# Final-row normalization and the hand-over of the last attention row to the residual adds

A Trainium2 kernel in raw Bass, reviewed for correctness before it was run.

## The reference

~~~python
import numpy as np
import jax
import jax.numpy as jnp
def _softmax(x, axis=-1):
    return jax.nn.softmax(x, axis=axis)
def _gelu(x):
    return jax.nn.gelu(x, approximate=True)
def _silu(x):
    return jax.nn.silu(x)
def _sigmoid(x):
    return jax.nn.sigmoid(x)
def _layernorm(x, axis=-1, eps=1e-05):
    m = jnp.mean(x, axis=axis, keepdims=True)
    v = jnp.var(x, axis=axis, keepdims=True)
    return (x - m) / jnp.sqrt(v + eps)
def _scatter_add(tgt, idx, src, axis=0):
    return tgt.at[idx].add(src)
def _segment_sum(src, seg, n):
    return jax.ops.segment_sum(src, seg, n)
kernel_name = 'mk_xattn_seq_d1_seqx_r2_4e2fd5'
def setup_inputs(seed: int=0):
    np.random.seed(seed)
    _w = jnp.asarray
    def _rec_inputs():
        import jax
        import jax.numpy as jnp
        _rk = jax.random.key(seed)
        x = 7.22e-05 + 1 * jax.random.normal(jax.random.fold_in(_rk, 1), (32, 512, 512), jnp.float32)
        _lenS = 512 - jax.random.randint(jax.random.fold_in(_rk, 7), (32,), 0, max(1, 512 // 4) + 1, jnp.int32)
        _lenS2 = 512 - jax.random.randint(jax.random.fold_in(_rk, 8), (32,), 0, max(1, 512 // 4) + 1, jnp.int32)
        _ctx_1024P = jax.random.normal(jax.random.fold_in(_rk, 11), (32, 16, 512), jnp.float32)
        _ctx_1024c = jax.random.dirichlet(jax.random.fold_in(_rk, 511), 0.3 * jnp.ones((16,), jnp.float32), (32, 512))
        _ctx_1024t = jnp.einsum('bsk,bkd->bsd', _ctx_1024c, _ctx_1024P)
        _ctx_1024t = _ctx_1024t * jax.lax.rsqrt(jnp.mean(jnp.square(_ctx_1024t)) + 1e-12) * 0.953939
        ctx_1024 = 4.13588e-05 + 0.999923 * (_ctx_1024t + 0.3 * jax.random.normal(jax.random.fold_in(_rk, 611), (32, 512, 512), jnp.float32))
        return (x, ctx_1024)
    x, ctx_1024 = _rec_inputs()
    def _L0_xattn_setup():
        import jax, jax.numpy as jnp
        import numpy as np
        NH = 16
        key = jax.random.key(seed)
        ks = jax.random.split(key, 5)
        B, N, D = (4, 1024, 512)
        return {'tgt': jax.random.normal(ks[0], (B, N, D), dtype=jnp.float32), 'memory': jax.random.normal(ks[1], (B, N, D), dtype=jnp.float32), 'Wq': jax.random.normal(ks[2], (D, D), dtype=jnp.float32) * (1.0 / np.sqrt(D)), 'Wk': jax.random.normal(ks[3], (D, D), dtype=jnp.float32) * (1.0 / np.sqrt(D)), 'Wv': jax.random.normal(ks[4], (D, D), dtype=jnp.float32) * (1.0 / np.sqrt(D))}
    _L0_xattn_all = _L0_xattn_setup()
    _L0_xattn_in = {k: v for k, v in _L0_xattn_all.items() if k in ('Wq', 'Wk', 'Wv')}
    del _L0_xattn_all
    return {'x': x, 'ctx_1024': ctx_1024, 'L0_xattn_Wq': _L0_xattn_in['Wq'], 'L0_xattn_Wk': _L0_xattn_in['Wk'], 'L0_xattn_Wv': _L0_xattn_in['Wv']}
def reference(x, ctx_1024, L0_xattn_Wq, L0_xattn_Wk, L0_xattn_Wv):
    import jax
    import jax.numpy as jnp
    def _L0_xattn_ref(tgt, memory, Wq, Wk, Wv):
        import jax, jax.numpy as jnp
        import numpy as np
        NH = 16
        B, N, D = tgt.shape
        dk = D // NH
        scale = 1.0 / np.sqrt(dk)
        q = (tgt @ Wq.T).reshape(B, N, NH, dk).transpose(0, 2, 1, 3)
        k = (memory @ Wk.T).reshape(B, N, NH, dk).transpose(0, 2, 1, 3)
        v = (memory @ Wv.T).reshape(B, N, NH, dk).transpose(0, 2, 1, 3)
        scores = jnp.einsum('bhqd,bhkd->bhqk', q, k) * scale
        probs = jax.nn.softmax(scores, axis=-1)
        att = jnp.einsum('bhqk,bhkd->bhqd', probs, v)
        att = att.transpose(0, 2, 1, 3).reshape(B, N, D)
        tgt2 = att[0]
        return tgt + tgt2
    x = _L0_xattn_ref(x, ctx_1024, L0_xattn_Wq, L0_xattn_Wk, L0_xattn_Wv)
    return x
_drawn_inputs = setup_inputs
def setup_inputs(seed=0):
    import zlib
    import numpy as np
    out = dict(_drawn_inputs(seed))
    spreads = {}
    factors = {}
    for name, (base, spread) in spreads.items():
        noise = np.random.default_rng([zlib.crc32(name.encode()), seed]).standard_normal(out[name].shape)
        drawn = base * np.exp(spread * noise) if base else spread * noise
        out[name] = jnp.asarray(drawn.astype(out[name].dtype))
    for name, factor in factors.items():
        out[name] = (out[name] * factor).astype(out[name].dtype)
    return out
~~~

## The kernel before

This version passed the check below.

~~~python
from contextlib import ExitStack
import concourse.bass as bass
from concourse import mybir
F32 = mybir.dt.float32
F32R = mybir.dt.float32r
ALU = mybir.AluOpType
ACT = mybir.ActivationFunctionType
AX_X = mybir.AxisListType.X
P = 128
HEADS = 16
DK = 32
HPG = P // DK
BPS = 2
ROWS = 2
def cross_attention_add(nc, x, ctx, wq, wk, wv, out):
    B, N, D = x.shape
    T = N // P
    C = D // P
    HG = HEADS // HPG
    GROUPS = B // BPS
    SLOTS = GROUPS + 2
    PAIR = 2
    PAIRS = HEADS // PAIR
    S_BANKS = 4
    PT_BANK, BACK_BANK, ATT_T_BANK = 4, 6, 7
    PT_SLOTS = 6
    WARM_UP, KEEP_UP = 7, 16
    SCALE = float(DK) ** -0.5
    HI, LO = 0, 1
    SIDES = (slice(0, T // 2), slice(T // 2, T))
    PASSES = ((HI, HI), (HI, LO), (LO, HI))
    POOL_GROUPS = (1, 3, 5, 7, 9, 11, 13, 14, 15)
    DVE_GROUPS = (0, 2, 4, 6, 8, 10, 12)
    LAST_HALF = T // ROWS - 1
    FIRST, SECOND, ROW_1, ROW_2, ROW_3 = 1, 2, 3, 4, 5
    HALVED = range(12)
    POOL_HALVED, DVE_HALVED = (1, 3, 5, 7, 9, 11), (0, 2, 4, 6, 8, 10)
    POOL_WHOLE, DVE_WHOLE = (13, 15), (12, 14)
    FRESH = SLOTS - GROUPS
    BY_ROWS = range(FRESH, FRESH + 13)
    ADDED_BY_ROWS, STORED_BY_ROWS = (1, 2, 3, 4, 5, 6, 7, 8), (1, 2, 3, 4)
    LAST_ROW_DVE_GROUPS = (5, 6, 7, 8, 1, 2, 3, 4)
    WHOLE_POOL_GROUPS = (9, 11, 13, 15)
    WHOLE_DVE_GROUPS = (0, 10, 12, 14)
    LAST_STORE_ORDER = (5, 6, 7, 8, 1, 2, 3, 4, 0, 9, 10, 11, 12, 13, 14, 15)
    FIRST_ORDER = (1, 3, 0, 5, 2, 4, 7, 6, 8, 9, 10, 11)
    SECOND_ORDER = (1, 3, 0, 5, 2, 7, 9, 4, 11, 6, 8, 10, 12, 13, 15, 14)
    assert T == 4 and C == 4 and HG == 4 and N == 512 and D == HEADS * DK
    x_rows = x.rearrange("b (j p r) d -> p j b r d", p=P, r=ROWS)
    out_rows = out.rearrange("b (j p r) d -> p j b r d", p=P, r=ROWS)
    with ExitStack() as stack:
        def sb(name, shape, dtype=F32, where=stack):
            return where.enter_context(nc.sbuf_tensor(name, shape, dtype))
        def sem(name):
            return stack.enter_context(nc.semaphore(name))
        WQ_RAW, WK_RAW, CTX_RAW, WV_RAW, WK_T, CTX_T, WV_T = 8, 9, 10, 11, 12, 14, 16
        SPARE, SPARE_HEADS = 13, (6, 7)
        with ExitStack() as early:
            sb("low_slots", [P, WQ_RAW, BPS, ROWS, D], where=early)
            wq_raw = sb("wq_raw", [P, C, D], where=early)
            wk_raw = sb("wk_raw", [P, C, D], where=early)
            ctx_raw = sb("ctx_raw", [P, T, D], where=early)
            wv_raw = sb("wv_raw", [P, C, D], where=early)
            wk_t = sb("wk_t", [P, C, 2, D], F32R, where=early)
            ctx_t = sb("ctx_t", [P, C, 2, N], F32R, where=early)
            wv_t = sb("wv_t", [P, C, 2, D], F32R, where=early)
        slots = sb("slots", [P, SLOTS, BPS, ROWS, D])
        ident = sb("ident", [P, P])
        att_rows = sb("att_rows", [P, ROWS, D])
        att, q_raw = att_rows[:, 0, :], att_rows[:, 1, :]
        x0_t = q_raw.rearrange("p (c n) -> p c n", c=C)
        last_att = att_rows.rearrange("p r d -> p (r d)")
        q_t = sb("q_t", [P, 2, HG, 2, P], F32R)
        wq_t = sb("wq_t", [P, C, D])
        k_t = sb("k_t", [P, HG, 2, N], F32R)
        v = sb("v", [P, T, D])
        probs = sb("probs", [P, 2, N])
        probs_t = sb("probs_t", [P, PT_SLOTS, T, P])
        att_t = sb("att_t", [P, HG, P])
        neg_max = sb("neg_max", [P, HEADS])
        row_sum = sb("row_sum", [P, HEADS])
        recip = sb("recip", [P, HEADS])
        bank = stack.enter_context(nc.psum_tensor("bank", [P, 8, 512], F32))
        att_t_ps = bank[:, ATT_T_BANK, :].rearrange("p (g n) -> p g n", g=HG)
        x0_loaded, wq_loaded, wv_loaded = (sem(n) for n in ("x0_loaded", "wq_loaded", "wv_loaded"))
        ctx_loaded, wk_loaded = ([sem(f"{what}_loaded{n}") for n in range(len(SIDES))] for what in ("ctx", "wk"))
        loaded = [[sem(f"loaded{J}_{g}") for g in range(GROUPS)] for J in range(T // ROWS)]
        row_2_loaded = {g: sem(f"row_2_loaded{g}") for g in BY_ROWS}
        row_2_added = {g: sem(f"row_2_added{g}") for g in ADDED_BY_ROWS}
        added = [sem(f"added{g}") for g in range(GROUPS)]
        stored = [sem(f"stored{g}") for g in range(GROUPS)]
        half_values_done = sem("half_values_done")
        ident_ready, zeros_ready = sem("ident_ready"), sem("zeros_ready")
        bank_filled, dve_evacuated, act_evacuated = sem("bank_filled"), sem("dve_evacuated"), sem("act_evacuated")
        scores_ready, max_ready, exp_ready = sem("scores_ready"), sem("max_ready"), sem("exp_ready")
        transposed, probs_t_ready = sem("transposed"), sem("probs_t_ready")
        att_t_summed, att_t_ready = sem("att_t_summed"), sem("att_t_ready")
        att_back, recip_ready, att_ready, att_ps_ready = (
            sem("att_back"), sem("recip_ready"), sem("att_ready"), sem("att_ps_ready"))
        JOBS = [("ctx_t", 0, 1), ("ctx_t", 1, 2), ("ctx_t", 2, 3), ("ctx_t", 3, 4), ("wk_t", 0, 0), ("wk_t", 1, 6),
                ("wk_t", 2, 5), ("wk_t", 3, 7), ("wq_t", 0, 0), ("wq_t", 1, 6), ("wq_t", 2, 5), ("wq_t", 3, 7),
                ("x0_t", 0, 0), ("k_t", 0, 1), ("k_t", 1, 2), ("k_t", 2, 3), ("k_t", 3, 4), ("wv_t", 0, 6),
                ("q", 0, 5), ("wv_t", 1, 1), ("q_t", 0, 7), ("wv_t", 2, 0), ("x0_t", 1, 4), ("wv_t", 3, 2),
                ("v", 0, 6), ("v", 1, 7), ("v", 2, 6), ("v", 3, 7), ("q", 1, 0), ("q_t", 1, PT_BANK)]
        for j in range(2, T):
            JOBS += [("x0_t", j, ATT_T_BANK), ("q", j, ATT_T_BANK), ("q_t", j, ATT_T_BANK)]
        number = {(what, i): n for n, (what, i, _) in enumerate(JOBS)}
        SPLIT = ("wk_t", "ctx_t", "wv_t", "k_t", "q_t")
        BY_ACT = [what != "v" for what, *_ in JOBS]
        BY_DVE = [what == "v" or what in SPLIT for what, *_ in JOBS]
        def job_bank(what, i):
            return bank[:, JOBS[number[what, i]][-1], :]
        def dest(what, i, half=HI):
            if what == "x0_t":
                return x0_t
            if what == "q":
                return q_raw
            if what == "q_t":
                return q_t[:, i % 2, :, half, :]
            if what == "wq_t":
                return wq_t[:, i, :]
            if what == "wk_t":
                return wk_t[:, i, half, :]
            return {"ctx_t": ctx_t, "wv_t": wv_t, "k_t": k_t}[what][:, i, half, :]
        def as_dest(ps, to):
            return ps.rearrange("p (c n) -> p c n", n=P) if len(to.shape) == 3 else ps
        def emptied(eng, what, i):
            n = number[what, i] + 1
            eng.wait_ge(act_evacuated, sum(BY_ACT[:n]))
            eng.wait_ge(dve_evacuated, sum(BY_DVE[:n]))
        def scores_through(j, h):
            if j == 0:
                return h // HPG + 1
            return HG + (j - 1) * (PAIRS - 1) + (1 if h < HPG else h // PAIR)
        def place_of_probs_t(j, h):
            if j == 0 and h in SPARE_HEADS:
                return slots[:, SPARE, 0, h % ROWS, :].rearrange("p (t n) -> p t n", n=P)
            n = j * HEADS + h
            return probs_t[:, (n if n < SPARE_HEADS[0] else n - len(SPARE_HEADS)) % PT_SLOTS, :, :]
        def whole_slot(g):
            return 16 * (BPS if g == SPARE else 1)
        def slot_of(J, g):
            return (J * GROUPS + g) % SLOTS
        def rows_of(J, g, r, cols=slice(0, D)):
            return slots[:, slot_of(J, g), :, r, cols]
        def cols_of(unit, g):
            if g in HALVED and unit != ROW_1:
                return slice(0, D // 2) if unit == FIRST else slice(D // 2, D)
            return slice(0, D)
        def steps(unit, g):
            return unit if g in HALVED else unit - 1
        block = stack.enter_context(nc.Block())
        @block.sync
        def _(sp):
            def load(J, g):
                sp.dma_start(slots[:, slot_of(J, g), :, :, :], x_rows[:, J, 2 * g:2 * g + 2, :, :]).then_inc(
                    loaded[J][g], 16)
            def load_batch(g, b):
                sp.dma_start(slots[:, g, b, :, :], x_rows[:, 0, BPS * g + b, :, :]).then_inc(loaded[0][g], 16)
            def store(unit, g):
                sp.wait_ge(added[g], steps(unit, g))
                r, cols = unit // ROW_1, cols_of(unit, g)
                sp.dma_start(out_rows[:, 0, 2 * g:2 * g + 2, r, cols], rows_of(0, g, r, cols)).then_inc(stored[g], 16)
            def store_slot(g):
                if g in ADDED_BY_ROWS:
                    sp.wait_ge(row_2_added[g], 1)
                sp.wait_ge(added[g], steps(ROW_1, g) + 1)
                sp.dma_start(out_rows[:, LAST_HALF, 2 * g:2 * g + 2, :, :],
                             slots[:, slot_of(LAST_HALF, g), :, :, :]).then_inc(stored[g], 16)
            def store_last_row(r, g):
                if r == 0:
                    sp.wait_ge(row_2_added[g], 1)
                else:
                    sp.wait_ge(added[g], steps(ROW_1, g) + 1)
                sp.dma_start(out_rows[:, LAST_HALF, 2 * g:2 * g + 2, r, :], rows_of(LAST_HALF, g, r)).then_inc(
                    stored[g], 16)
            def reload_row(r, g):
                old = slot_of(LAST_HALF, g)
                sp.wait_ge(stored[old], steps(SECOND if r == 0 else ROW_1, old) * 16)
                sp.dma_start(rows_of(LAST_HALF, g, r), x_rows[:, LAST_HALF, 2 * g:2 * g + 2, r, :]).then_inc(
                    row_2_loaded[g] if r == 0 else loaded[LAST_HALF][g], 16)
            def reload(g):
                if g in BY_ROWS:
                    reload_row(1, g)
                else:
                    old = slot_of(LAST_HALF, g)
                    sp.wait_ge(stored[old], steps(ROW_1, old) * 16)
                    load(LAST_HALF, g)
            for n, rows in enumerate(SIDES):
                sp.dma_start(ctx_raw[:, rows, :], ctx[0].rearrange("(p t) d -> p t d", p=P)[:, rows, :]).then_inc(
                    ctx_loaded[n], 16)
            for n, rows in enumerate(SIDES):
                sp.dma_start(wk_raw[:, rows, :], wk.rearrange("(p t) d -> p t d", p=P)[:, rows, :]).then_inc(
                    wk_loaded[n], 16)
            sp.dma_start(wq_raw[:, :, :], wq.rearrange("(p t) d -> p t d", p=P)).then_inc(wq_loaded, 16)
            sp.dma_start(slots[:, 0, 0, :, :], x_rows[:, 0, 0, :, :]).then_inc(x0_loaded, 16)
            sp.dma_start(wv_raw[:, :, :], wv.rearrange("(p t) d -> p t d", p=P)).then_inc(wv_loaded, 16)
            sp.dma_start(slots[:, 0, 1, :, :], x_rows[:, 0, 1, :, :]).then_inc(loaded[0][0], 16)
            for g in range(1, GROUPS):
                if g == WQ_RAW:
                    sp.wait_ge(bank_filled, number["wq_t", C - 1] + 1)
                if g == WK_RAW:
                    sp.wait_ge(bank_filled, number["wk_t", C - 1] + 1)
                if g == WV_RAW:
                    sp.wait_ge(bank_filled, number["wv_t", C - 1] + 1)
                if g == WK_T:
                    sp.wait_ge(bank_filled, number["k_t", HG - 1] + 1)
                if g == SPARE:
                    load_batch(g, 1)
                elif g < CTX_T:
                    load(0, g)
            sp.wait_ge(half_values_done, 1)
            load(0, CTX_T)
            load(LAST_HALF, 0)
            sp.wait_ge(bank_filled, number["v", T - 1] + 1)
            load(0, CTX_T + 1)
            load(LAST_HALF, 1)
            sp.wait_ge(att_t_summed, SPARE_HEADS[-1] // HPG + 1)
            load_batch(SPARE, 0)
            LAG, ROW_LAG = 5, 5
            for g in FIRST_ORDER:
                store(FIRST, g)
            for n, g in enumerate(SECOND_ORDER):
                store(SECOND, g)
                if n >= ROW_LAG:
                    reload_row(0, FRESH + SECOND_ORDER[n - ROW_LAG])
            for g in SECOND_ORDER[GROUPS - ROW_LAG:len(BY_ROWS)]:
                reload_row(0, FRESH + g)
            for g in range(GROUPS):
                store(ROW_1, g)
                if g >= LAG:
                    reload(g - LAG + FRESH)
            for g in range(GROUPS - LAG + FRESH, GROUPS):
                reload(g)
            for g in STORED_BY_ROWS:
                store_last_row(0, g)
            for g in LAST_STORE_ORDER:
                if g in STORED_BY_ROWS:
                    store_last_row(1, g)
                else:
                    store_slot(g)
            for g in range(GROUPS):
                sp.wait_ge(stored[g], (steps(ROW_1, g) + (ROWS if g in STORED_BY_ROWS else 1)) * 16)
        @block.gpsimd
        def _(pool):
            nc.gpsimd.memset(ident[:, :], 0.0).then_inc(ident_ready, 1)
            pool.wait_ge(ident_ready, 1)
            nc.gpsimd.affine_select(out=ident[:, :], in_=ident[:, :], compare_op=ALU.not_equal, fill=1.0, base=0,
                                    pattern=[[-1, P]], channel_multiplier=1).then_inc(ident_ready, 1)
            for unit, groups in ((FIRST, POOL_HALVED), (SECOND, POOL_HALVED + POOL_WHOLE), (ROW_1, POOL_GROUPS)):
                pool.wait_ge(att_ready, unit)
                for g in groups:
                    pool.wait_ge(loaded[0][g], whole_slot(g))
                    a = att[:, cols_of(unit, g)]
                    xs = rows_of(0, g, unit // ROW_1, cols_of(unit, g))
                    nc.gpsimd.tensor_tensor(xs, xs, a.unsqueeze(1).to_broadcast([P, BPS, a.shape[1]]),
                                            ALU.add).then_inc(added[g], 1)
            pool.wait_ge(att_ready, ROW_2)
            for g in ADDED_BY_ROWS:
                if g in BY_ROWS:
                    pool.wait_ge(row_2_loaded[g], 16)
                else:
                    pool.wait_ge(loaded[LAST_HALF][g], 16)
                xs = rows_of(LAST_HALF, g, 0)
                nc.gpsimd.tensor_tensor(xs, xs, att.unsqueeze(1).to_broadcast([P, BPS, D]),
                                        ALU.add).then_inc(row_2_added[g], 1)
            pool.wait_ge(att_ready, ROW_3)
            for g in WHOLE_POOL_GROUPS:
                if g in BY_ROWS:
                    pool.wait_ge(row_2_loaded[g], 16)
                pool.wait_ge(loaded[LAST_HALF][g], 16)
                xs = slots[:, slot_of(LAST_HALF, g), :, :, :].rearrange("p b r d -> p b (r d)")
                nc.gpsimd.tensor_tensor(xs, xs, last_att.unsqueeze(1).to_broadcast([P, BPS, ROWS * D]),
                                        ALU.add).then_inc(added[g], 1)
        @block.tensor
        def _(pe):
            mm = nc.tensor.matmul
            raws = {"wq_t": wq_raw, "wk_t": wk_raw, "ctx_t": ctx_raw, "wv_t": wv_raw}
            def bank_free(what, i):
                n = number[what, i]
                users = [m for m in range(n) if JOBS[m][-1] == JOBS[n][-1]]
                if users:
                    emptied(pe, *JOBS[users[-1]][:2])
            def turn(what, i, side=slice(0, T)):
                ps = job_bank(what, i)
                if side.start == 0:
                    bank_free(what, i)
                for m in range(side.start, side.stop):
                    to = ps[:, m::T] if what in ("wq_t", "wk_t", "wv_t") else ps[:, m * P:(m + 1) * P]
                    if what == "x0_t":
                        raw = slots[:, slot_of(i // ROWS, 0), 0, i % ROWS, m * P:(m + 1) * P]
                    elif what == "q_t":
                        raw = q_raw[:, m * P:(m + 1) * P]
                    else:
                        raw = raws[what][:, m, i * P:(i + 1) * P]
                    last = nc.tensor.transpose(to, raw, ident[:, :])
                if side.stop == T:
                    last.then_inc(bank_filled, 1)
            def query_chunk(j, c):
                if c == 0:
                    bank_free("q", j)
                    if j == 1:
                        pe.wait_ge(exp_ready, 3 * HPG + 1)
                    emptied(pe, "x0_t", j)
                last = mm(job_bank("q", j), x0_t[:, c, :], wq_t[:, c, :], start=(c == 0), stop=(c == C - 1))
                if c == C - 1:
                    last.then_inc(bank_filled, 1)
            def raw_queries_out(j):
                pe.wait_ge(act_evacuated, sum(BY_ACT[:number["q", j] + 1]))
            def turn_queries(j):
                raw_queries_out(j)
                if j == 1:
                    pe.wait_ge(probs_t_ready, HEADS - 1)
                turn("q_t", j)
            def keys(c, a, b):
                for what, half in (("wk_t", a), ("ctx_t", b)):
                    if half == HI:
                        pe.wait_ge(act_evacuated, sum(BY_ACT[:number[what, c] + 1]))
                    else:
                        emptied(pe, what, c)
                for g in range(HG):
                    if (c, a, b) == (0, HI, HI):
                        bank_free("k_t", g)
                    last = mm(job_bank("k_t", g), wk_t[:, c, a, g * P:(g + 1) * P], ctx_t[:, c, b, :],
                              start=((c, a, b) == (0, HI, HI)), stop=((c, a, b) == (C - 1, LO, HI)))
                    if (c, a, b) == (C - 1, LO, HI):
                        last.then_inc(bank_filled, 1)
            def value_chunk(t, c):
                if c == 0:
                    bank_free("v", t)
                if t == 0:
                    emptied(pe, "wv_t", c)
                for a, b in PASSES:
                    last = mm(job_bank("v", t), ctx_t[:, c, a, t * P:(t + 1) * P], wv_t[:, c, b, :],
                              start=(c == 0 and (a, b) == PASSES[0]), stop=(c == C - 1 and (a, b) == PASSES[-1]))
                if c == C - 1:
                    last.then_inc(bank_filled, 1)
                if (t, c) == (T - 1, C // 2 - 1):
                    last.then_inc(half_values_done, 1)
            def scores(j, heads_at_once, low_queries_fresh=False):
                for a, b in PASSES:
                    if a == LO and low_queries_fresh:
                        emptied(pe, "q_t", j)
                    for h in heads_at_once:
                        g, rows = h // HPG, slice(h % HPG * DK, (h % HPG + 1) * DK)
                        last = mm(bank[:, h % S_BANKS, :], q_t[rows, j % 2, g, a, :], k_t[rows, g, b, :],
                                  start=((a, b) == PASSES[0]), stop=((a, b) == PASSES[-1]))
                last.then_inc(scores_ready, 1)
            def score_group(j, g):
                if j == 0:
                    emptied(pe, "k_t", g)
                if j * HG + g > 0:
                    pe.wait_ge(exp_ready, j * HEADS + g * HPG)
                if j == 1:
                    pe.wait_ge(act_evacuated, sum(BY_ACT[:number["q_t", 1] + 1]))
                scores(j, range(g * HPG, (g + 1) * HPG), low_queries_fresh=j == 1)
            def score_pair(j, pair):
                pe.wait_ge(exp_ready, j * HEADS + pair * PAIR - PAIR)
                scores(j, range(pair * PAIR, (pair + 1) * PAIR))
            def turn_probs(j, h):
                pe.wait_ge(exp_ready, j * HEADS + h + 1)
                if j * HEADS + h >= 2:
                    pe.wait_ge(probs_t_ready, j * HEADS + h - 1)
                for t in range(T):
                    last = nc.tensor.transpose(bank[:, PT_BANK + h % 2, t * P:(t + 1) * P],
                                               probs[:, h % 2, t * P:(t + 1) * P], ident[:, :])
                last.then_inc(transposed, 1)
            def weigh_values(j, g):
                pe.wait_ge(probs_t_ready, j * HEADS + (g + 1) * HPG)
                if j * HG + g > 0:
                    pe.wait_ge(att_t_ready, j * HG + g)
                for t in range(T):
                    for i in range(HPG):
                        h = g * HPG + i
                        last = mm(att_t_ps[i * DK:(i + 1) * DK, g, :], v[:, t, h * DK:(h + 1) * DK],
                                  place_of_probs_t(j, h)[:, t, :], start=(t == 0), stop=(t == T - 1),
                                  tile_position=(0, i * DK))
                last.then_inc(att_t_summed, 1)
            def turn_back(j, groups=range(HG), before=None):
                pe.wait_ge(att_t_ready, j * HG + groups.stop)
                if before is not None:
                    g = (DVE_WHOLE if before == SECOND else DVE_GROUPS)[-1]
                    pe.wait_ge(added[g], steps(before, g))
                for g in groups:
                    last = nc.tensor.transpose(bank[:, ATT_T_BANK if j == T - 1 else BACK_BANK, g * P:(g + 1) * P],
                                               att_t[:, g, :], ident[:, :])
                last.then_inc(att_back, 1)
            def turn_x0(j):
                if j == ROWS:
                    pe.wait_ge(loaded[LAST_HALF][0], 16)
                turn("x0_t", j)
            def heads(j):
                more = j + 1 < T
                turn_probs(j, 0)
                if j > 1:
                    turn_back(j - 1, before=SECOND + j - 2)
                turn_probs(j, 1)
                score_pair(j, 2)
                turn_probs(j, 2)
                turn_probs(j, 3)
                score_pair(j, 3)
                turn_probs(j, 4)
                turn_probs(j, 5)
                weigh_values(j, 0)
                score_pair(j, 4)
                turn_probs(j, 6)
                if more:
                    pe.wait_ge(att_t_ready, j * HG + 1)
                    query_chunk(j + 1, 0)
                turn_probs(j, 7)
                if more:
                    query_chunk(j + 1, 1)
                score_pair(j, 5)
                turn_probs(j, 8)
                if more:
                    query_chunk(j + 1, 2)
                turn_probs(j, 9)
                if more:
                    query_chunk(j + 1, 3)
                score_pair(j, 6)
                turn_probs(j, 10)
                if more:
                    raw_queries_out(j + 1)
                weigh_values(j, 1)
                turn_probs(j, 11)
                if more:
                    pe.wait_ge(att_t_ready, j * HG + 2)
                    turn_queries(j + 1)
                score_pair(j, 7)
                turn_probs(j, 12)
                turn_probs(j, 13)
                if more:
                    emptied(pe, "q_t", j + 1)
                weigh_values(j, 2)
                turn_probs(j, 14)
                if j + 2 < T:
                    pe.wait_ge(att_t_ready, j * HG + 3)
                    turn_x0(j + 2)
                turn_probs(j, 15)
                if more:
                    score_group(j + 1, 0)
                if j + 2 < T:
                    emptied(pe, "x0_t", j + 2)
                weigh_values(j, 3)
            pe.wait_ge(zeros_ready, 1)
            for _ in range(WARM_UP):
                mm(bank[:, 7, 0:P], att_t[:, 0, :], att_t[:, 0, :], start=True, stop=True)
            pe.wait_ge(ident_ready, 2)
            for n, side in enumerate(SIDES):
                pe.wait_ge(ctx_loaded[n], 16)
                for c in range(C):
                    turn("ctx_t", c, side)
            for n, side in enumerate(SIDES):
                pe.wait_ge(wk_loaded[n], 16)
                for c in range(C):
                    turn("wk_t", c, side)
            keys(0, HI, HI)
            keys(0, HI, LO)
            keys(0, LO, HI)
            keys(1, HI, HI)
            pe.wait_ge(wq_loaded, 16)
            turn("wq_t", 0)
            keys(1, HI, LO)
            keys(1, LO, HI)
            turn("wq_t", 1)
            keys(2, HI, HI)
            keys(2, HI, LO)
            turn("wq_t", 2)
            keys(2, LO, HI)
            turn("wq_t", 3)
            keys(3, HI, HI)
            pe.wait_ge(x0_loaded, 16)
            turn("x0_t", 0)
            keys(3, HI, LO)
            keys(3, LO, HI)
            query_chunk(0, 0)
            query_chunk(0, 1)
            pe.wait_ge(wv_loaded, 16)
            turn("wv_t", 0)
            query_chunk(0, 2)
            query_chunk(0, 3)
            turn("wv_t", 1)
            turn_queries(0)
            turn("wv_t", 2)
            turn("x0_t", 1)
            turn("wv_t", 3)
            for c in range(C):
                value_chunk(0, c)
            emptied(pe, "wv_t", C - 1)
            score_group(0, 0)
            value_chunk(1, 0)
            value_chunk(1, 1)
            turn_probs(0, 0)
            value_chunk(1, 2)
            turn_probs(0, 1)
            value_chunk(1, 3)
            turn_probs(0, 2)
            value_chunk(2, 0)
            turn_probs(0, 3)
            score_group(0, 1)
            value_chunk(2, 1)
            value_chunk(2, 2)
            turn_probs(0, 4)
            value_chunk(2, 3)
            value_chunk(3, 0)
            turn_probs(0, 5)
            value_chunk(3, 1)
            value_chunk(3, 2)
            turn_probs(0, 6)
            score_group(0, 2)
            turn_probs(0, 7)
            value_chunk(3, 3)
            turn_probs(0, 8)
            emptied(pe, "v", T - 1)
            weigh_values(0, 0)
            turn_probs(0, 9)
            weigh_values(0, 1)
            turn_probs(0, 10)
            turn_back(0, range(HG // 2))
            score_group(0, 3)
            turn_probs(0, 11)
            weigh_values(0, 2)
            turn_probs(0, 12)
            turn_probs(0, 13)
            query_chunk(1, 0)
            turn_probs(0, 14)
            query_chunk(1, 1)
            turn_probs(0, 15)
            query_chunk(1, 2)
            query_chunk(1, 3)
            weigh_values(0, 3)
            turn_queries(1)
            turn_back(0, range(HG // 2, HG))
            pe.wait_ge(att_t_ready, HG)
            turn_x0(2)
            score_group(1, 0)
            pe.wait_ge(probs_t_ready, HEADS)
            for _ in range(KEEP_UP):
                nc.tensor.transpose(bank[:, PT_BANK + 1, 0:P], ident[:, :], ident[:, :])
            heads(1)
            heads(2)
            heads(3)
            turn_back(3)
        @block.scalar
        def _(act):
            def empty(what, i):
                act.wait_ge(bank_filled, number[what, i] + 1)
                ps, to = job_bank(what, i), dest(what, i)
                if what == "q":
                    nc.scalar.mul(to, ps, SCALE).then_inc(act_evacuated, 1)
                else:
                    nc.scalar.copy(to, as_dest(ps, to)).then_inc(act_evacuated, 1)
            def exponent(j, h):
                act.wait_ge(max_ready, j * HEADS + h + 1)
                if j * HEADS + h >= 2:
                    act.wait_ge(transposed, j * HEADS + h - 1)
                nc.scalar.activation(probs[:, h % 2, :], bank[:, h % S_BANKS, :], ACT.Exp, bias=neg_max[:, h:h + 1],
                                     scale=1.0, accum_out=row_sum[:, h:h + 1]).then_inc(exp_ready, 1)
            def copy_transposed(j, h):
                act.wait_ge(transposed, j * HEADS + h + 1)
                n, spare = j * HEADS + h, len(SPARE_HEADS)
                before = n - PT_SLOTS - (spare if n < PT_SLOTS + SPARE_HEADS[-1] + 1 else 0)
                if before >= 0:
                    act.wait_ge(att_t_summed, before // HPG + 1)
                nc.scalar.copy(place_of_probs_t(j, h),
                               bank[:, PT_BANK + h % 2, :].rearrange("p (t n) -> p t n", t=T)).then_inc(probs_t_ready, 1)
            def heads(j):
                for h in range(HEADS):
                    exponent(j, h)
                    if h > 0:
                        copy_transposed(j, h - 1)
                    if h == 10 and j + 1 < T:
                        empty("q", j + 1)
                    if h == 12 and j + 1 < T:
                        empty("q_t", j + 1)
                    if h == 15 and j + 2 < T:
                        empty("x0_t", j + 2)
                copy_transposed(j, HEADS - 1)
            for what, i, _ in JOBS[:number["wv_t", C - 1] + 1]:
                empty(what, i)
            exponent(0, 0)
            exponent(0, 1)
            copy_transposed(0, 0)
            exponent(0, 2)
            copy_transposed(0, 1)
            exponent(0, 3)
            copy_transposed(0, 2)
            copy_transposed(0, 3)
            exponent(0, 4)
            exponent(0, 5)
            copy_transposed(0, 4)
            exponent(0, 6)
            copy_transposed(0, 5)
            exponent(0, 7)
            copy_transposed(0, 6)
            exponent(0, 8)
            copy_transposed(0, 7)
            exponent(0, 9)
            exponent(0, 10)
            copy_transposed(0, 8)
            exponent(0, 11)
            copy_transposed(0, 9)
            copy_transposed(0, 10)
            copy_transposed(0, 11)
            exponent(0, 12)
            exponent(0, 13)
            exponent(0, 14)
            copy_transposed(0, 12)
            exponent(0, 15)
            copy_transposed(0, 13)
            copy_transposed(0, 14)
            copy_transposed(0, 15)
            empty("q", 1)
            empty("q_t", 1)
            empty("x0_t", 2)
            for j in range(1, T):
                heads(j)
        @block.vector
        def _(dve):
            def empty(what, i):
                ps = job_bank(what, i)
                if what == "v":
                    dve.wait_ge(bank_filled, number[what, i] + 1)
                    nc.vector.tensor_copy(v[:, i, :], ps).then_inc(dve_evacuated, 1)
                else:
                    high, low = dest(what, i, HI), dest(what, i, LO)
                    dve.wait_ge(act_evacuated, sum(BY_ACT[:number[what, i] + 1]))
                    nc.vector.tensor_tensor(low, as_dest(ps, low), high.bitcast(F32),
                                            ALU.subtract).then_inc(dve_evacuated, 1)
            def head_max(j, h):
                dve.wait_ge(scores_ready, scores_through(j, h))
                nc.vector.tensor_reduce(neg_max[:, h:h + 1], bank[:, h % S_BANKS, :], AX_X, ALU.max,
                                        negate=True).then_inc(max_ready, 1)
            def invert_sums(j, g):
                dve.wait_ge(exp_ready, j * HEADS + (g + 1) * HPG)
                if j > 0 and g == 0:
                    dve.wait_ge(att_ps_ready, SECOND + j - 1)
                cols = slice(g * HPG, (g + 1) * HPG)
                nc.vector.reciprocal(recip[:, cols], row_sum[:, cols]).then_inc(recip_ready, 1)
            def copy_att_t(j, g):
                dve.wait_ge(att_t_summed, j * HG + g + 1)
                nc.vector.tensor_copy(att_t[:, g, :], att_t_ps[:, g, :]).then_inc(att_t_ready, 1)
            def normalize(unit, hs=slice(0, HEADS), before=None):
                j = max(unit - SECOND, 0)
                cols = slice(hs.start * DK, hs.stop * DK)
                dve.wait_ge(att_back, unit)
                dve.wait_ge(recip_ready, j * HG + hs.stop // HPG)
                if before is not None:
                    g = (POOL_WHOLE if before == SECOND else POOL_GROUPS)[-1]
                    dve.wait_ge(added[g], steps(before, g))
                to = att_rows[:, 1 if j == T - 1 else 0, cols]
                back = bank[:, ATT_T_BANK if j == T - 1 else BACK_BANK, cols].rearrange("p (h d) -> p h d", d=DK)
                inverse = recip[:, hs].unsqueeze(2).to_broadcast([P, hs.stop - hs.start, DK])
                nc.vector.tensor_tensor(to.rearrange("p (h d) -> p h d", d=DK), back, inverse,
                                        ALU.mult).then_inc(att_ready, 1)
                if unit == SECOND:
                    empty("q_t", 1)
                nc.vector.tensor_tensor(back, back, inverse, ALU.mult).then_inc(att_ps_ready, 1)
            def add(unit, g):
                dve.wait_ge(att_ps_ready, unit)
                dve.wait_ge(loaded[0][g], whole_slot(g))
                if g == 0:
                    dve.wait_ge(x0_loaded, 16)
                xs = rows_of(0, g, unit // ROW_1, cols_of(unit, g))
                a = bank[:, BACK_BANK, cols_of(unit, g)]
                nc.vector.tensor_tensor(xs, xs, a.unsqueeze(1).to_broadcast([P, BPS, a.shape[1]]),
                                        ALU.add).then_inc(added[g], 1)
            def add_last_row(g):
                dve.wait_ge(att_ps_ready, ROW_3)
                dve.wait_ge(loaded[LAST_HALF][g], 16)
                xs = rows_of(LAST_HALF, g, 1)
                nc.vector.tensor_tensor(xs, xs, bank[:, ATT_T_BANK, :].unsqueeze(1).to_broadcast([P, BPS, D]),
                                        ALU.add).then_inc(added[g], 1)
            def add_whole(g):
                dve.wait_ge(att_ps_ready, ROW_3)
                if g in BY_ROWS:
                    dve.wait_ge(row_2_loaded[g], 16)
                dve.wait_ge(loaded[LAST_HALF][g], 16)
                xs = slots[:, slot_of(LAST_HALF, g), :, :, :].rearrange("p b r d -> p b (r d)")
                back = bank[:, BACK_BANK:ATT_T_BANK + 1, :].rearrange("p r d -> p (r d)")
                nc.vector.tensor_tensor(xs, xs, back.unsqueeze(1).to_broadcast([P, BPS, ROWS * D]),
                                        ALU.add).then_inc(added[g], 1)
            def heads(j, unit, adds):
                for h in range(HPG, HEADS):
                    if h == 2 * HPG:
                        copy_att_t(j, 0)
                    if h == HEADS - 2 and j + 1 < T:
                        empty("q_t", j + 1)
                    head_max(j, h)
                    if h == HEADS - 3:
                        copy_att_t(j, 1)
                    if h == HEADS - 1:
                        copy_att_t(j, 2)
                    if h % HPG == 2 and h > HPG:
                        invert_sums(j, h // HPG - 1)
                    half = bool(adds) and cols_of(unit, adds[0]) != slice(0, D)
                    if adds and (h % 2 == 1 or half):
                        add(unit, adds.pop(0))
                    if adds and h % 2 == 1 and half and cols_of(unit, adds[0]) != slice(0, D):
                        add(unit, adds.pop(0))
                invert_sums(j, HG - 1)
                if j + 1 < T:
                    head_max(j + 1, 0)
                    head_max(j + 1, 1)
                copy_att_t(j, HG - 1)
                if j + 1 < T:
                    head_max(j + 1, 2)
                    head_max(j + 1, 3)
            nc.vector.memset(att_t[:, 0, :], 0.0).then_inc(zeros_ready, 1)
            for what, i, _ in JOBS[:number["wv_t", C - 1] + 1]:
                if what in SPLIT:
                    empty(what, i)
            empty("v", 0)
            for h in range(HPG):
                head_max(0, h)
            empty("v", 1)
            for h in range(HPG, 2 * HPG):
                head_max(0, h)
            empty("v", 2)
            head_max(0, 8)
            head_max(0, 9)
            empty("v", 3)
            head_max(0, 10)
            head_max(0, 11)
            invert_sums(0, 0)
            copy_att_t(0, 0)
            invert_sums(0, 1)
            copy_att_t(0, 1)
            normalize(FIRST, slice(0, HEADS // 2))
            for h in range(3 * HPG, HEADS):
                head_max(0, h)
            invert_sums(0, 2)
            copy_att_t(0, 2)
            for g in DVE_HALVED:
                add(FIRST, g)
            invert_sums(0, 3)
            copy_att_t(0, 3)
            normalize(SECOND, slice(HEADS // 2, HEADS))
            head_max(1, 0)
            head_max(1, 1)
            add(SECOND, DVE_HALVED[0])
            head_max(1, 2)
            add(SECOND, DVE_HALVED[1])
            head_max(1, 3)
            heads(1, SECOND, list(DVE_HALVED[2:] + DVE_WHOLE))
            normalize(ROW_1, before=SECOND)
            add(ROW_1, DVE_GROUPS[0])
            heads(2, ROW_1, list(DVE_GROUPS[1:]))
            normalize(ROW_2, before=ROW_1)
            heads(3, None, [])
            normalize(ROW_3)
            for g in LAST_ROW_DVE_GROUPS:
                add_last_row(g)
            for g in WHOLE_DVE_GROUPS:
                add_whole(g)
_INS = ["x", "ctx_1024", "L0_xattn_Wq", "L0_xattn_Wk", "L0_xattn_Wv"]
def kernel(**inputs):
    import numpy as _np
    import concourse.bacc as _bacc
    from concourse import mybir as _mybir
    from concourse.bass_utils import run_bass_kernel_spmd as _run
    nc = _bacc.Bacc("TRN2", target_bir_lowering=False, num_devices=1)
    arrays, args = {}, []
    for name in _INS:
        a = _np.ascontiguousarray(inputs[name])
        arrays[f"in_{name}_dram"] = a
        args.append(nc.dram_tensor(f"in_{name}_dram", a.shape, _mybir.dt.from_np(a.dtype), kind="ExternalInput").ap())
    shape = arrays["in_x_dram"].shape
    out = nc.dram_tensor("out_0_dram", shape, _mybir.dt.float32, kind="ExternalOutput").ap()
    cross_attention_add(nc, *args, out)
    r = _run(nc, [arrays], core_ids=[0])
    return r.results[0]["out_0_dram"]
~~~

## The change

The attention row of the last query tile is needed twice: in PSUM for the vector engine's own residual adds, and in SBUF for GpSimd's whole-slot adds. The change normalizes that row in PSUM first and skips the separate multiply into SBUF. The vector engine can then start its first last-row add, and so the first of the final stores, one instruction earlier. The SBUF copy that GpSimd needs is made afterwards by a plain `tensor_copy` of the already normalized bank.

~~~diff
--- before.py
+++ after.py
@@ -647,16 +647,20 @@
                 dve.wait_ge(recip_ready, j * HG + hs.stop // HPG)
                 if before is not None:
                     g = (POOL_WHOLE if before == SECOND else POOL_GROUPS)[-1]
                     dve.wait_ge(added[g], steps(before, g))
-                to = att_rows[:, 1 if j == T - 1 else 0, cols]
+                to = att[:, cols]
                 back = bank[:, ATT_T_BANK if j == T - 1 else BACK_BANK, cols].rearrange("p (h d) -> p h d", d=DK)
                 inverse = recip[:, hs].unsqueeze(2).to_broadcast([P, hs.stop - hs.start, DK])
-                nc.vector.tensor_tensor(to.rearrange("p (h d) -> p h d", d=DK), back, inverse,
-                                        ALU.mult).then_inc(att_ready, 1)
+                if unit != ROW_3:
+                    nc.vector.tensor_tensor(to.rearrange("p (h d) -> p h d", d=DK), back, inverse,
+                                            ALU.mult).then_inc(att_ready, 1)
                 if unit == SECOND:
                     empty("q_t", 1)
                 nc.vector.tensor_tensor(back, back, inverse, ALU.mult).then_inc(att_ps_ready, 1)
+            def keep_last_att():
+                dve.wait_ge(att_ps_ready, ROW_3)
+                nc.vector.tensor_copy(att_rows[:, 1, :], bank[:, ATT_T_BANK, :]).then_inc(att_ready, 1)
             def add(unit, g):
                 dve.wait_ge(att_ps_ready, unit)
                 dve.wait_ge(loaded[0][g], whole_slot(g))
                 if g == 0:
@@ -748,9 +752,11 @@
             heads(2, ROW_1, list(DVE_GROUPS[1:]))
             normalize(ROW_2, before=ROW_1)
             heads(3, None, [])
             normalize(ROW_3)
-            for g in LAST_ROW_DVE_GROUPS:
+            add_last_row(LAST_ROW_DVE_GROUPS[0])
+            keep_last_att()
+            for g in LAST_ROW_DVE_GROUPS[1:]:
                 add_last_row(g)
             for g in WHOLE_DVE_GROUPS:
                 add_whole(g)
 _INS = ["x", "ctx_1024", "L0_xattn_Wq", "L0_xattn_Wk", "L0_xattn_Wv"]
~~~

## The check

The check is the build for the chip, then a run in the instruction-level simulator with its race detector on. The run must end, and the outputs must be finite and agree with the reference within bounds. The ways it can end:

A. it passes
B. a data race: two accesses to the same memory (SBUF, PSUM or DRAM) that nothing orders, a PSUM bank conflict among them
C. a semaphore race: a wait that different increments can meet, or an increment or clear that is not ordered with a wait and can change what the wait sees
D. deadlock or hang: instructions wait on each other for ever, whether the build finds the cycle, the simulator stops, or the run times out
E. NaN or inf turns up in an output or on the way
F. wrong values: finite, but they differ from the reference by more than the check allows
G. a read of memory that was never written or still holds another tile's data, or an access out of bounds
H. the build refuses the kernel: no space, an operand or instruction that the hardware rules do not allow, or a check of the builder such as low-precision accumulation
I. the chip stops the program with an error

## The review, before the run

The change touches `normalize`, a new `keep_last_att`, and the tail of the vector stream. The objects involved are `att_rows`, PSUM bank 7 (`ATT_T_BANK`), `att_ready` and `att_ps_ready`.

**Counts on `att_ready`.** `normalize` runs for FIRST, SECOND, ROW_1, ROW_2 and ROW_3. The guard `if unit != ROW_3` leaves four increments there, and `keep_last_att` supplies the fifth. GpSimd, the only waiter, waits for 1, 2, 3, 4 and then `pool.wait_ge(att_ready, ROW_3)`, which is 5. All increments come from the vector engine in program order, so no wait can be met by the wrong one.

**Counts on `att_ps_ready`.** The in-place multiply still runs in every call, giving five increments. The tail waits for 5, and `invert_sums` waits for 2, 3 and 4 as before.

**Destination of the first multiply.** `to = att[:, cols]` equals the old `att_rows[:, 0, cols]` for every j below 3. For j = 3 the old row 1 target is not used, because that multiply is skipped. Row 0, which holds the ROW_2 result that GpSimd may still be reading, is therefore not overwritten. This would be the dangerous mistake, and the guard closes it.

**Bank 7, read after write on one engine.** The in-place multiply writes bank 7. `keep_last_att` has its own `dve.wait_ge(att_ps_ready, ROW_3)` before reading it, and `add_last_row` and `add_whole` have the same wait. After the multiply bank 7 is only read, and only by the vector engine. PE's last write there is `turn_back(3)`, ordered by `dve.wait_ge(att_back, unit)` with unit 5. ACT's last read of bank 7 is the `q_t` evacuation for j = 3, long before. No bank conflict.

**`att_rows` row 1, which is also `q_raw` and `x0_t`.** ACT last writes it for `q`, 3, and PE last reads it in `turn("q_t", 3)`. The vector engine has passed `empty("q_t", 3)`, which waits for ACT's `q_t` copy, which in turn waits for PE's `bank_filled`. The later copy inherits that order. GpSimd reads row 1 only through `last_att`, after `att_ready` reaches 5. Its ROW_2 adds read row 0, which is disjoint.

**Deadlock.** This is the place that deserves the least trust, because GpSimd's last phase now sits behind `add_last_row(5)`, which waits for `loaded[LAST_HALF][5]`.
- That load is `reload_row(1, 5)`, into slot (16 + 5) % 18 = 3, once `stored[3]` reaches 3 × 16.
- SP issues it in the ROW_1 loop at g = 8, so it needs only ROW_1 stores of groups 0 to 8.
- Those need ROW_1 adds by both engines, none of which depends on `att_ready` = 5.
- SP's first store of a last-half row comes after all reloads. The new edge closes no cycle.

**Adds and stores.** `LAST_ROW_DVE_GROUPS[0]` and `[1:]` cover 5, 6, 7, 8, 1, 2, 3, 4 once each, so `added[g]` totals are unchanged. Groups 9, 11, 13 and 15 still get one whole add on GpSimd. `store_slot`, `store_last_row` and the closing `stored` waits still match.

**Shapes and legality.** The copy is [128, 512] fp32 from PSUM to SBUF on the vector engine, which may read PSUM. GpSimd gets only SBUF operands. The slice of `att` is the kind GpSimd's adds already use.

**Uninitialised reads.** `last_att` row 0 comes from ROW_2 and row 1 from the copy. Both are fully written before GpSimd reads them.

**Numerics.** The copied value is the same fp32 product as before, so results are unchanged.

Chances: A 94%, B 2%, C 1%, D 1%, E 0.3%, F 0.7%, G 0.3%, H 0.5%, I 0.2%.

Forecast: A

## The result

The version passed the check. It also gave the right result on a Trainium2 chip.

## An earlier try

An earlier version of this change failed with a data race:

~~~text
PsumBankConflict: PSUM bank conflict (core 0): DVE READ(bank) and the earlier Activation READ(bank) both use PSUM bank 7, partitions 0-31, and nothing orders them: the earlier instruction is Activation instruction #161 and engine DVE is only synchronized with Activation instructions through #160. Two engines may not access one 2048-byte PSUM bank within the same 32-partition quadrant at the same time, reads included and whether or not their bytes overlap (here partitions 0-127 on Activation and 0-127 on DVE): the bank is one single-ported RAM per partition and the hardware does not arbitrate. On trn2 the NEFF runs to completion and NRT reports TRAINIUM_NC_ERROR_TYPE_PSUM_COLLISION (NRT_EXEC_COMPLETED_WITH_ERR, code 1004), a colliding read can return corrupted data and a colliding Activation or DVE write is mostly dropped; measured for every pairing of a PE write, an Activation read or write and a DVE read or write in one block, clean across quadrants and across banks. Order the two with a semaphore wait, or put them on different banks. (neuron-cc's scheduler fences such pairs, in a pass concourse does not run; Tile serializes the accesses to each PSUM bank.)
[cut]
~~~

From that version to this one:

~~~diff
--- before.py
+++ after.py
@@ -615,8 +615,6 @@
             empty("x0_t", 2)
             for j in range(1, T):
                 heads(j)
-            act.wait_ge(att_ps_ready, ROW_3)
-            nc.scalar.copy(att_rows[:, 1, :], bank[:, ATT_T_BANK, :]).then_inc(att_ready, 1)
         @block.vector
         def _(dve):
             def empty(what, i):
@@ -659,6 +657,9 @@
                 if unit == SECOND:
                     empty("q_t", 1)
                 nc.vector.tensor_tensor(back, back, inverse, ALU.mult).then_inc(att_ps_ready, 1)
+            def keep_last_att():
+                dve.wait_ge(att_ps_ready, ROW_3)
+                nc.vector.tensor_copy(att_rows[:, 1, :], bank[:, ATT_T_BANK, :]).then_inc(att_ready, 1)
             def add(unit, g):
                 dve.wait_ge(att_ps_ready, unit)
                 dve.wait_ge(loaded[0][g], whole_slot(g))
@@ -752,7 +753,9 @@
             normalize(ROW_2, before=ROW_1)
             heads(3, None, [])
             normalize(ROW_3)
-            for g in LAST_ROW_DVE_GROUPS:
+            add_last_row(LAST_ROW_DVE_GROUPS[0])
+            keep_last_att()
+            for g in LAST_ROW_DVE_GROUPS[1:]:
                 add_last_row(g)
             for g in WHOLE_DVE_GROUPS:
                 add_whole(g)
~~~

## Which parts matter

Each of these was run through the same check:

- the change without its part at lines 651 to 655 (from `to = att_rows[:, 1 if j == T - 1 else 0, cols]`) of the kernel before: failed with a data race ("RaceCondition: Single-core race (core 0) / WRITE(att_rows) without proper synchronization with prior op READ(att_rows) which is Pool instruction #39, but this WRITE is only synchronized with Pool instructions through #30. / Prior Instruction I-363 :  PL TensorTensor wait:S[loaded1_9]>=16 out=[dt.float32@slots_set+14336:[[36864, 128], [1, 2048]]] in=[dt.float32@slots_set+14336:[[36864, 128], [1, 2048]], dt.float32@att_rows_set:[[1024, 128], [0, 2], [1, 1024]]] op=AluOpType.add  update:S[added9]++1")
- the change without its part at lines 752 to 752 (from `for g in LAST_ROW_DVE_GROUPS:`) of the kernel before: deadlocked ("DeadlockException: Deadlock detected! / simulate(): machine quiescent with 5 timeline(s) still parked — deadlock: /   core 0 I-2481: parked on SemWait { wait: SyncWait { sync_type: semaphore, id: 97, ant_name: Some("barrier_Pool_Activation_PE_DVE_SP_release"), wait_mode: sem_ge_imm, wait_value: Some(1), wait_reg: None }, receive_overhead_ns: 4 }")

## Why

The SBUF copy of the last attention row must keep three things right: who reads bank 7, how often `att_ready` rises, and when row 1 of `att_rows` is written. A run shown above bears on each.

**Bank 7 has one reader.** After `turn_back(3)` the row sits in bank 7. `normalize(ROW_3)` waits for `att_back` at 5, multiplies in place and raises `att_ps_ready` to 5. From there `add_last_row`, `keep_last_att` and `add_whole` all run on the vector engine, one after another, each behind a wait for `att_ps_ready` at `ROW_3`.

The earlier try made the copy with `nc.scalar.copy(att_rows[:, 1, :], bank[:, ATT_T_BANK, :])` on the scalar engine. It waited for the same `att_ps_ready`, so it was ordered after the multiply. Nothing ordered it against the vector engine's adds, which read the same bank.

The tool reported that read against a DVE read. The count agrees: the scalar engine has 24 evacuations up to `wv_t` 3, 128 instructions for 64 heads and 8 later evacuations. That makes 160, so the copy is its 161st. The Trainium skill's PSUM page says that two reads at once from different engines in one bank and quadrant collide as well. Moving the copy to the vector engine removes the second party.

**`att_ready` counts five, once each.** The guard `if unit != ROW_3` leaves four increments in `normalize`, and `keep_last_att` adds the fifth. GpSimd's last phase waits at `pool.wait_ge(att_ready, ROW_3)`.

With the tail left as before, `keep_last_att` is defined but never called. The count stops at 4, and that run deadlocked. In code order GpSimd reaches its wait after the ROW_2 adds, and no later instruction raises the semaphore. SP then cannot pass `store_slot(9)`: `added[9]` stays at 3 and 4 is asked for. The message prints only one of the five parked timelines, at a closing barrier, so these two waits come from the code.

**Row 1 is written before GpSimd may read it.** In the run with the old `normalize` body, its multiply still wrote row 1 and raised `att_ready` to 5. GpSimd was released, and `keep_last_att` then wrote row 1 a second time.

The tool names the read: the whole add on `loaded1_9`, `added9`, over 1024 columns of `att_rows`. The vector engine was synchronized only through Pool #30, nine back from #39. Eight ROW_2 adds and this add fill that gap, so #30 is the last ROW_1 add. That is the one `normalize(ROW_2, before=ROW_1)` waits for.

In the passing version the copy is the only ROW_3 write to `att_rows`, and GpSimd's reads of row 1 wait for it. Row 0, which GpSimd's ROW_2 adds may still be reading, is untouched, because the guard skips the multiply whose `to` now names it. Dropping the guard while keeping `to = att[:, cols]` would overwrite row 0; not run.

**No new cycle.** `keep_last_att` stands behind `add_last_row(5)`, which needs a load that SP issues in its ROW_1 loop. That loop needs nothing from `att_ready` at 5.

`keep_last_att` repeats a wait for `att_ps_ready` that `add_last_row(5)` has already passed on the same engine; no run was made without it, nor with the copy at another place in the tail. No timing is shown.

## On a chip

The version also gave the right result on a Trainium2 chip, so for this version the check and the result on the chip agree. Nothing shown says whether the first final stores start earlier on the chip, which is the gain the reordering aims at.

## The review in hindsight

The forecast of A was right. Two steps decided it: the count "four increments there, and `keep_last_att` supplies the fifth", and the remark that after the multiply bank 7 is read "only by the vector engine". The runs bear out both: without the call the kernel deadlocked, and with a scalar-engine reader the bank conflicted.

The review called overwriting row 0 the dangerous mistake. The run without the `normalize` part failed elsewhere, by a second write to row 1 after GpSimd had been released. The review's statement that GpSimd reads row 1 only after `att_ready` reaches 5 covers the passing version, but it did not spell out that an increment left in `normalize` would release GpSimd too early.

The deadlock trace through `reload_row(1, 5)` and `stored[3]` holds up and was worth doing, since GpSimd's release had moved behind an add that waits for a load.

## What to carry to other kernels

When the write that releases a consumer is moved to a later instruction, move its semaphore increment with it and remove the old one. Here keeping the old write and increment gave a race, and leaving out the new one gave a deadlock. When a copy out of PSUM is handed to another engine, check it against every other reader of that bank and not only against the writer, since two engines reading one bank in the same quadrant at the same time conflict too.
